# Cross-attention and FFN block kernel: earlier first key load, reordered tail steps, PE filler matmuls around the two whole-tensor scales, regrouped down-projection quantization

A Trainium2 kernel in raw Bass, reviewed for correctness before it was run.

## The reference

~~~python
import numpy as np
import jax
import jax.numpy as jnp
def _softmax(x, axis=-1):
    return jax.nn.softmax(x, axis=axis)
def _gelu(x):
    return jax.nn.gelu(x, approximate=True)
def _silu(x):
    return jax.nn.silu(x)
def _sigmoid(x):
    return jax.nn.sigmoid(x)
def _layernorm(x, axis=-1, eps=1e-05):
    m = jnp.mean(x, axis=axis, keepdims=True)
    v = jnp.var(x, axis=axis, keepdims=True)
    return (x - m) / jnp.sqrt(v + eps)
def _scatter_add(tgt, idx, src, axis=0):
    return tgt.at[idx].add(src)
def _segment_sum(src, seg, n):
    return jax.ops.segment_sum(src, seg, n)
kernel_name = 'mk_xattn_ffn_d1_seqx_r2_3396af'
def setup_inputs(seed: int=0):
    np.random.seed(seed)
    _w = jnp.asarray
    def _rec_inputs():
        import jax
        import jax.numpy as jnp
        _rk = jax.random.key(seed)
        x = -0.000125 + 0.9999 * jax.random.normal(jax.random.fold_in(_rk, 1), (8, 512, 512), jnp.float32)
        _lenS = 512 - jax.random.randint(jax.random.fold_in(_rk, 7), (8,), 0, max(1, 512 // 4) + 1, jnp.int32)
        _lenS2 = 77 - jax.random.randint(jax.random.fold_in(_rk, 8), (8,), 0, max(1, 77 // 4) + 1, jnp.int32)
        _ctx_768P = jax.random.normal(jax.random.fold_in(_rk, 11), (8, 16, 384), jnp.float32)
        _ctx_768c = jax.random.dirichlet(jax.random.fold_in(_rk, 511), 0.3 * jnp.ones((16,), jnp.float32), (8, 77))
        _ctx_768t = jnp.einsum('bsk,bkd->bsd', _ctx_768c, _ctx_768P)
        _ctx_768t = _ctx_768t * jax.lax.rsqrt(jnp.mean(jnp.square(_ctx_768t)) + 1e-12) * 0.953939
        ctx_768 = 0.00272024 + 0.999456 * (_ctx_768t + 0.3 * jax.random.normal(jax.random.fold_in(_rk, 611), (8, 77, 384), jnp.float32))
        return (x, ctx_768)
    x, ctx_768 = _rec_inputs()
    def _L0_xattn_setup():
        import jax, jax.numpy as jnp
        import numpy as np
        QUERY_DIM = 512
        CONTEXT_DIM = 384
        HEADS = 8
        DIM_HEAD = 64
        INNER = HEADS * DIM_HEAD
        key = jax.random.key(seed)
        ks = jax.random.split(key, 7)
        B, S, L = (8, 2048, 77)
        x = jax.random.normal(ks[0], (B, S, QUERY_DIM), dtype=jnp.float32)
        context = jax.random.normal(ks[1], (B, L, CONTEXT_DIM), dtype=jnp.float32)
        Wq = jax.random.normal(ks[2], (QUERY_DIM, INNER), dtype=jnp.float32) * QUERY_DIM ** (-0.5)
        Wk = jax.random.normal(ks[3], (CONTEXT_DIM, INNER), dtype=jnp.float32) * CONTEXT_DIM ** (-0.5)
        Wv = jax.random.normal(ks[4], (CONTEXT_DIM, INNER), dtype=jnp.float32) * CONTEXT_DIM ** (-0.5)
        Wo = jax.random.normal(ks[5], (INNER, QUERY_DIM), dtype=jnp.float32) * INNER ** (-0.5)
        bo = jax.random.normal(ks[6], (QUERY_DIM,), dtype=jnp.float32) * 0.01
        return {'x': x, 'context': context, 'Wq': Wq, 'Wk': Wk, 'Wv': Wv, 'Wo': Wo, 'bo': bo}
    _L0_xattn_all = _L0_xattn_setup()
    _L0_xattn_in = {k: v for k, v in _L0_xattn_all.items() if k in ('Wq', 'Wk', 'Wv', 'Wo', 'bo')}
    del _L0_xattn_all
    def _L0_ffn_setup():
        import jax, jax.numpy as jnp
        import numpy as np
        QMAX = 127.0
        def _ste_round(v):
            return v + jax.lax.stop_gradient(jnp.round(v) - v)
        def _act_fake_quant(x, clip_factor):
            scale = jax.nn.sigmoid(clip_factor) * jnp.max(jnp.abs(x)) / QMAX
            return jnp.clip(_ste_round(x / scale), -QMAX - 1.0, QMAX) * scale
        def _weight_fake_quant(w):
            scale = jnp.max(jnp.abs(w), axis=1, keepdims=True) / QMAX
            return jnp.clip(_ste_round(w / scale), -QMAX - 1.0, QMAX) * scale
        key = jax.random.key(seed)
        k1, k2, k3, k4 = jax.random.split(key, 4)
        B, S, H, I = (8, 4096, 512, 1408)
        return {'x': jax.random.normal(k1, (B, S, H), dtype=jnp.float32), 'clip_x': jnp.full((1,), 4.0, dtype=jnp.float32), 'clip_down': jnp.full((1,), 4.0, dtype=jnp.float32), 'w_gate': jax.random.normal(k2, (I, H), dtype=jnp.float32) * 0.02, 'w_up': jax.random.normal(k3, (I, H), dtype=jnp.float32) * 0.02, 'w_down': jax.random.normal(k4, (H, I), dtype=jnp.float32) * 0.02}
    _L0_ffn_all = _L0_ffn_setup()
    _L0_ffn_in = {k: v for k, v in _L0_ffn_all.items() if k in ('clip_x', 'clip_down', 'w_gate', 'w_up', 'w_down')}
    del _L0_ffn_all
    return {'x': x, 'ctx_768': ctx_768, 'L0_xattn_Wq': _L0_xattn_in['Wq'], 'L0_xattn_Wk': _L0_xattn_in['Wk'], 'L0_xattn_Wv': _L0_xattn_in['Wv'], 'L0_xattn_Wo': _L0_xattn_in['Wo'], 'L0_xattn_bo': _L0_xattn_in['bo'], 'L0_ffn_clip_x': _L0_ffn_in['clip_x'], 'L0_ffn_clip_down': _L0_ffn_in['clip_down'], 'L0_ffn_w_gate': _L0_ffn_in['w_gate'], 'L0_ffn_w_up': _L0_ffn_in['w_up'], 'L0_ffn_w_down': _L0_ffn_in['w_down']}
def reference(x, ctx_768, L0_xattn_Wq, L0_xattn_Wk, L0_xattn_Wv, L0_xattn_Wo, L0_xattn_bo, L0_ffn_clip_x, L0_ffn_clip_down, L0_ffn_w_gate, L0_ffn_w_up, L0_ffn_w_down):
    import jax
    import jax.numpy as jnp
    def _L0_xattn_ref(x, context, Wq, Wk, Wv, Wo, bo):
        import jax, jax.numpy as jnp
        import numpy as np
        QUERY_DIM = 512
        CONTEXT_DIM = 384
        HEADS = 8
        DIM_HEAD = 64
        INNER = HEADS * DIM_HEAD
        B, S, _ = x.shape
        L = context.shape[1]
        scale = DIM_HEAD ** (-0.5)
        q = (x @ Wq).reshape(B, S, HEADS, DIM_HEAD).transpose(0, 2, 1, 3)
        k = (context @ Wk).reshape(B, L, HEADS, DIM_HEAD).transpose(0, 2, 1, 3)
        v = (context @ Wv).reshape(B, L, HEADS, DIM_HEAD).transpose(0, 2, 1, 3)
        attn = jnp.einsum('bhsd,bhld->bhsl', q, k) * scale
        attn = jax.nn.softmax(attn, axis=-1)
        out = jnp.einsum('bhsl,bhld->bhsd', attn, v)
        out = out.transpose(0, 2, 1, 3).reshape(B, S, INNER)
        return out @ Wo + bo
    def _L0_ffn_ref(x, clip_x, clip_down, w_gate, w_up, w_down):
        import jax, jax.numpy as jnp
        import numpy as np
        QMAX = 127.0
        def _ste_round(v):
            return v + jax.lax.stop_gradient(jnp.round(v) - v)
        def _act_fake_quant(x, clip_factor):
            scale = jax.nn.sigmoid(clip_factor) * jnp.max(jnp.abs(x)) / QMAX
            return jnp.clip(_ste_round(x / scale), -QMAX - 1.0, QMAX) * scale
        def _weight_fake_quant(w):
            scale = jnp.max(jnp.abs(w), axis=1, keepdims=True) / QMAX
            return jnp.clip(_ste_round(w / scale), -QMAX - 1.0, QMAX) * scale
        xq = _act_fake_quant(x, clip_x[0])
        gate = jnp.einsum('bsh,ih->bsi', xq, _weight_fake_quant(w_gate))
        up = jnp.einsum('bsh,ih->bsi', xq, _weight_fake_quant(w_up))
        h = _act_fake_quant(jax.nn.silu(gate) * up, clip_down[0])
        return jnp.einsum('bsi,hi->bsh', h, _weight_fake_quant(w_down))
    x = x + _L0_xattn_ref(_layernorm(x, axis=-1), ctx_768, L0_xattn_Wq, L0_xattn_Wk, L0_xattn_Wv, L0_xattn_Wo, L0_xattn_bo)
    x = x + _L0_ffn_ref(_layernorm(x, axis=-1), L0_ffn_clip_x, L0_ffn_clip_down, L0_ffn_w_gate, L0_ffn_w_up, L0_ffn_w_down)
    return x
_drawn_inputs = setup_inputs
def setup_inputs(seed=0):
    import zlib
    import numpy as np
    out = dict(_drawn_inputs(seed))
    spreads = {}
    factors = {'L0_xattn_bo': 4.982}
    for name, (base, spread) in spreads.items():
        noise = np.random.default_rng([zlib.crc32(name.encode()), seed]).standard_normal(out[name].shape)
        drawn = base * np.exp(spread * noise) if base else spread * noise
        out[name] = jnp.asarray(drawn.astype(out[name].dtype))
    for name, factor in factors.items():
        out[name] = (out[name] * factor).astype(out[name].dtype)
    return out
~~~

## The kernel before

This version passed the check below.

Parts that the change does not touch are left out, as marked.

~~~python
import concourse.bass as bass
from concourse import mybir
from contextlib import ExitStack
class Chain:
    def __init__(self, nc, ctx):
        self.nc, self.ctx = nc, ctx
        self.sems, self.count = {}, {}
        self.queue = {k: [] for k in ("pe", "act", "dve", "pool", "sp")}
        self.seen = {k: {} for k in self.queue}
    def add(self, engine, fn, waits=(), sig=None, by=1):
        need = []
        for tok in waits:
            if tok is None:
                continue
            name, value = tok
            if self.seen[engine].get(name, 0) < value:
                self.seen[engine][name] = value
                need.append((self.sems[name], value))
        sem = None
        if sig is not None:
            if sig not in self.sems:
                self.sems[sig] = self.ctx.enter_context(self.nc.semaphore(sig))
# ... lines 23 to 26 left out
        return (sig, self.count[sig]) if sig is not None else None
    def dma(self, engine, out, in_, waits, sig):
        f32, f32r = mybir.dt.float32, mybir.dt.float32r
        out, in_ = (v.bitcast(f32) if v.dtype == f32r else v for v in (out, in_))
        return self.add(engine, lambda e: e.dma_start(out, in_), waits, sig, 16)
    def run(self, engine, e):
        for need, fn, sem, by in self.queue[engine]:
# ... lines 34 to 41 left out
def block_kernel(nc, x, xT, ctxT, Wq, Wk, Wv, Wo, bo, clip_x, clip_h, w_gate, w_up, w_down, out):
    f32, f32r, bf16 = mybir.dt.float32, mybir.dt.float32r, mybir.dt.bfloat16
    ALU, ACT, AX = mybir.AluOpType, mybir.ActivationFunctionType, mybir.AxisListType
    NB, L, H, D, I = 8, 77, 8, 512, 1408
    NT, NI = 32, 11
    HL = H * L
    MAGIC = 12582912.0
    EPS = 1e-5
    DEPTH = 6
    ctx = ExitStack()
    with ctx:
        c = Chain(nc, ctx)
        add, dma = c.add, c.dma
        def sb(stack, name, shape, dt=f32):
            return stack.enter_context(nc.sbuf_tensor(name, shape, dt))
        def dram(name, shape, dt):
            return nc.dram_tensor(name, shape, dt, kind="Internal").ap()
# ... lines 59 to 103 left out
        XR = 9
# ... lines 105 to 119 left out
        UR = 3
        P = sb(late, "P", [128, UR, 640])
        kbd = sb(late, "kbd", [128, 2, 2, 4, 2 * L], f32r)
        qs = sb(late, "qs", [128, 2, 2, 4, 512], f32r)
        RR = 3
# ... lines 125 to 139 left out
        SR = 3
# ... lines 141 to 144 left out
        QO = ctx.enter_context(nc.psum_tensor("QO", [128, 1024], f32))
        SP = ctx.enter_context(nc.psum_tensor("SP", [128, 1024], f32))
        PTP = ctx.enter_context(nc.psum_tensor("PTP", [128, 1024], f32))
        WOP = ctx.enter_context(nc.psum_tensor("WOP", [128, 512], f32))
        MI = ctx.enter_context(nc.psum_tensor("MI", [128, 512], f32))
        state = {"use": 0, "lo": []}
        def three(ps, pairs):
            def fn(e):
                n = len(pairs)
                for i, (lh, ll, rh, rl) in enumerate(pairs):
# ... lines 155 to 159 left out
        def qo_product(pairs_of, width, rows, waits, outs, out_waits):
# ... lines 161 to 163 left out
            free = state["lo"][n - 2] if n >= 2 else None
            t = add("pe", three(bank, pairs_of), [free, *waits], "qo_mm")
            for k, (view, hi, lo) in enumerate(outs(bank)):
                th = add("act", lambda e, a=hi, b=view: e.activation(a, b, ACT.Copy), [t, *out_waits],
# ... lines 168 to 173 left out
        def copy(engine, dst, src, waits, sig):
            if engine == "act":
                return add("act", lambda e: e.activation(dst, src, ACT.Copy), waits, sig)
            return add(engine, lambda e: e.tensor_copy(dst, src), waits, sig)
        def less(engine, dst, a, b, waits, sig):
            return add(engine, lambda e: e.tensor_tensor(dst, a, b.bitcast(f32), ALU.subtract), waits, sig)
        t_wq = dma("sp", wqr[:, :, :], Wq.rearrange("(k p) n -> p k n", p=128), [], "ld_wq")
        t_ctx = dma("sp", ctr[:, :, :], ctxT.rearrange("(k p) n -> p k n", p=128), [], "ld_ctx")
        t_wk = dma("sp", wkr[:, :, :], Wk.rearrange("(k p) n -> p k n", p=128), [], "ld_wk")
        xT_v = xT.rearrange("(k p) n -> p k n", p=128)
        def load_xT(b, waits):
            return dma("sp", xTr[:, :, :], xT_v[:, :, b * 512:(b + 1) * 512], waits, "ld_xT")
        t_xT = {0: load_xT(0, [])}
        t_wv = dma("sp", wvr[:, :, :], Wv.rearrange("(k p) n -> p k n", p=128), [], "ld_wv")
        x_v = x.rearrange("(t p) d -> t p d", p=128)
        t_xn = Tokens()
        def load_xn(n, waits):
            t_xn[n] = dma("sp", xn[:, n % XR, :], x_v[n], waits, f"ld_xn{n % XR}")
        load_xn(0, [])
        t_wo = dma("sp", wor[:, :, :], Wo.rearrange("(k p) n -> p k n", p=128), [], "ld_wo")
        for n in range(1, 4):
            load_xn(n, [])
        t_bo = dma("sp", bob[:, :], bo.partition_broadcast(128), [], "ld_bo")
        dma("act", clips[0:1, 0:1], clip_x.rearrange("(a n) -> a n", a=1), [], "ld_clip")
        t_clip = dma("act", clips[0:1, 1:2], clip_h.rearrange("(a n) -> a n", a=1), [], "ld_clip")
        t_ones = add("pool", lambda e: e.memset(ones[:, :], 1.0), [], "c_one")
        t_kz = add("pool", lambda e: e.memset(kst[:, :, :, :, :].bitcast(f32), 0.0), [], "c_kz")
        t_mh = add("pool", lambda e: e.memset(mhalf[:, :], -0.5), [], "c_mh")
        t_mg = add("pool", lambda e: e.memset(magic[:, :], MAGIC), [], "c_mg")
        t_id = []
        for m in (identF, identB):
            t = add("pool", lambda e, m=m: e.memset(m[:, :], 0.0), [], "c_id")
            t_id.append(add("pool", lambda e, m=m: e.affine_select(
                out=m[:, :], in_=m[:, :], compare_op=ALU.not_equal, fill=1.0, base=0,
                pattern=[[-1, 128]], channel_multiplier=1), [t], "c_id"))
        t_idF, t_idB = t_id
        def colsum(e):
            for k in range(4):
                m = e.matmul(WOP[:, :], ones[:, :], wqr[:, k, :], start=(k == 0), stop=(k == 3))
            return m
        t_cs = add("pe", colsum, [t_ones, t_wq], "wq_sum")
        for k in range(3):
            t = copy("act", cts[:, 0, k, :], ctr[:, k, :], [t_ctx], "sp_hi")
            t_ctxl = less("dve", cts[:, 1, k, :], ctr[:, k, :], cts[:, 0, k, :], [t], "sp_lo")
        for k in range(3):
            t = copy("act", wks[:, 0, k, :], wkr[:, k, :], [t_wk], "sp_hi")
            t_wkl = less("dve", wks[:, 1, k, :], wkr[:, k, :], wks[:, 0, k, :], [t], "sp_lo")
        t_k = {}
        def k_part(half, j):
            s = slice(half * 308, half * 308 + 308)
            w = slice(j * 128, j * 128 + 128)
            b4 = slice(4 * half, 4 * half + 4)
            pairs = [(wks[:, 0, k, w], wks[:, 1, k, w], cts[:, 0, k, s], cts[:, 1, k, s])
                     for k in range(3)]
            last = qo_product(pairs, 308, 128, [t_ctxl, t_wkl], lambda bank: [
                (bank[64 * g:64 * g + 64, :].rearrange("p (b l) -> p b l", b=4),
                 kst[64 * g:64 * g + 64, b4, 0, j, L * g:L * g + L],
                 kst[64 * g:64 * g + 64, b4, 1, j, L * g:L * g + L]) for g in range(2)], [t_kz])
            if j == 3:
                for b0, b1 in ((0, 1), (1, 4)) if half == 0 else ((4, 8),):
                    t = dma("sp", kd[b0:b1].rearrange("b p n -> p b n"),
                            kst[:, b0:b1].rearrange("p b a j n -> p b (a j n)"), list(last), f"st_k{b0}")
                    for b in range(b0, b1):
                        t_k[b] = t
            return last[1]
        t_wql, t_xTs = [], {0: []}
        for m in range(8):
            if m < 4:
                t = add("dve", lambda e, k=m: e.scalar_tensor_tensor(
                    out=wqr[:, k, :], in0=WOP[:, :], scalar=-1.0 / D, in1=wqr[:, k, :],
                    op0=ALU.mult, op1=ALU.add), [t_cs], "wq_c")
            t_kl = k_part(m // 4, m % 4)
            if m < 4:
                t = copy("act", wqs[:, 0, m, :], wqr[:, m, :], [t], "sp_hi")
                t_wql = [less("pool", wqs[:, 1, m, :], wqr[:, m, :], wqs[:, 0, m, :], [t], "wq_lo")]
            elif m < 6:
                for k, eng in ((2 * (m - 4), "dve"), (2 * (m - 4) + 1, "pool")):
                    t = copy("act", xTs[:, 0, k, :], xTr[:, k, :], [t_xT[0]], "xT_hi")
                    t = less(eng, xTs[:, 1, k, :], xTr[:, k, :], xTs[:, 0, k, :], [t], "xT_lo_" + eng)
                    t_xTs[0] = t_xTs[0][-1:] + [t]
        t_c = ("wq_c", 4)
        t_v = Tokens()
        def v_rows(r):
            m = min(128, NB * L - r * 128)
            w = slice(r * 128, r * 128 + m)
            pairs = [(cts[:, 0, k, w], cts[:, 1, k, w], wvs[:, 0, k, :], wvs[:, 1, k, :])
                     for k in range(3)]
            last = qo_product(pairs, 512, m, [t_wvl, t_ctxl], lambda bank: [
                (bank, vst[0:m, r % 2, 0, :], vst[0:m, r % 2, 1, :])], [t_v.get(r - 2)])
            t_v[r] = dma("sp", vd[r * 128:r * 128 + m], vst[0:m, r % 2], list(last), f"st_v{r % 2}")
        t_qh, t_S, t_sub, t_PT, t_PV, t_pl, t_Wo = [Tokens() for _ in range(7)]
        t_kb, t_vb, t_exp, t_norm, t_r8, t_xb, t_x1, t_x1s, t_n2, t_n2s, t_am, t_mv2, t_r2 = [
            Tokens() for _ in range(13)]
        t_bn1, t_qlo, t_oss, t_st2, t_wmx, t_wsc = [Tokens() for _ in range(6)]
        def q_chunk(b, m):
            w = slice(m * 128, m * 128 + 128)
            pairs = [(wqs[:, 0, k, w], wqs[:, 1, k, w], xTs[:, 0, k, :], xTs[:, 1, k, :])
                     for k in range(4)]
            reuse = t_S.get(4 * (b - 2) + 3)
            last = qo_product(pairs, 512, 128, [*t_wql, *t_xTs[b]], lambda bank: [
                (bank, qs[:, b % 2, 0, m, :], qs[:, b % 2, 1, m, :])],
                [reuse, t_wkl, t_ctxl, *t_wql, t_wvl, t_wol])
            t_qlo[b] = last[1]
            t_qh[b, m] = ("qo_mm", c.count["qo_mm"])
        def load_kb(b):
            t_kb[b] = dma("sp", kbd[:, b % 2].rearrange("p a j n -> p (a j n)"), kd[b],
                          [t_k[b], t_S.get(4 * (b - 2) + 3), t_kl], f"ld_kb{b % 2}")
        BLOCKS = [(0, 0), (1, 0), (1, 1), (2, 1), (2, 2), (3, 2), (3, 3), (4, 3)]
        def load_vb(b):
            at = 0
            while at < HL:
                hh, l0, ch, p0 = at // L, at % L, at // 128, at % 128
                n = min(L - l0, 128 - p0)
                blk = BLOCKS.index((ch, hh // 2))
                t = dma("sp", vbd[p0:p0 + n, :, blk, (hh % 2) * 64:(hh % 2) * 64 + 64],
                        vd[b * L + l0:b * L + l0 + n, :, hh * 64:hh * 64 + 64],
                        [t_v[(b * L + L - 1) // 128], t_v[b * L // 128], t_PV.get(b - 1), t_vz], "ld_vb")
                at += n
            t_vb[b] = t
        def S(n):
            b, t = n // 4, n % 4
            w = slice(t * 128, t * 128 + 128)
            def fn(e):
                for j in range(4):
                    o = SP[:, (j // 2) * 512 + (j % 2) * 154:(j // 2) * 512 + (j % 2) * 154 + 154]
                    e.matmul(o, qs[:, b % 2, 0, j, w], kbd[:, b % 2, 0, j, :], start=(j % 2 == 0),
                             stop=False, skip_group_check=True)
                    e.matmul(o, qs[:, b % 2, 0, j, w], kbd[:, b % 2, 1, j, :], start=False,
                             stop=False, skip_group_check=True)
                    m = e.matmul(o, qs[:, b % 2, 1, j, w], kbd[:, b % 2, 0, j, :], start=False,
                                 stop=True, skip_group_check=True)
                return m
            t_S[n] = add("pe", fn, [t_qlo[b], t_kb[b], t_sub.get(n - 1)], "S_mm")
        S4 = SP[:, :].rearrange("p (a c) -> p a c", a=2)[:, :, 0:308].rearrange(
            "p a (h l) -> p a h l", h=4)
        t_mx, t_ag1, t_sum, t_rec = [Tokens() for _ in range(4)]
        def soft_max(n):
            mx = mx8[:, n % 2, :].rearrange("p (a h) -> p a h", a=2)
# ... lines 312 to 333 left out
        def PT(n):
            b, t = n // 4, n % 4
            def fn(e):
                for k in range(5):
                    m = e.transpose(PTP[:, k * 128:k * 128 + 128], P[:, n % UR, k * 128:k * 128 + 128],
# ... lines 339 to 354 left out
        def wo_bank(n):
            return {28: SP[:, 0:512], 29: SP[:, 512:1024], 31: PTP[:, 0:512]}.get(n, WOP[:, :])
        def wo(n):
            b, t = n // 4, n % 4
            w = slice(t * 128, t * 128 + 128)
            free = t_x1.get(n - 1) if n < 28 else (t_sub[31], None, t_x1[27], t_pl[31])[n - 28]
            for j in range(4):
                def fn(e, j=j):
                    e.matmul(wo_bank(n), os_[:, 0, j, w], wos[:, 0, j, :], start=(j == 0), stop=False)
                    e.matmul(wo_bank(n), os_[:, 0, j, w], wos[:, 1, j, :], start=False, stop=False)
# ... lines 365 to 378 left out
        def first_bias(n):
            t_xb[n] = add("pool", lambda e: e.tensor_tensor(xn[:, n % XR, :], xn[:, n % XR, :],
                                                            bob[:, :], ALU.add), [t_bn1[n], t_bo], "xb")
        def residual(n):
            k = n % RR
            t_x1[n] = add("dve", lambda e: e.tensor_tensor(x1[:, k, :], wo_bank(n), xn[:, n % XR, :],
                                                           ALU.add),
                          [t_Wo[n], t_xb[n], t_x1s.get(n - RR), t_n2.get(n - RR)] + t_flat, "x1")
            t_x1s[n] = dma("sp", x1d[n], x1[:, k, :], [t_x1[n]], f"st_x1_{k}")
        def second_stats(n):
            t_st2[n] = add("dve", lambda e: e.bn_stats(out=bn2[:, n % 2, :], in_=x1[:, n % RR, :]),
                           [t_x1[n]], "st2")
# ... lines 391 to 451 left out
        def w_turn(i, n):
            nb = w_row(i)[1]
            dst = [(MIb if k < 8 else PTb)[:, (k if k < 8 else k + 2) * 128:][:, 0:128] for k in range(nb)]
            def fn(e):
                for k in range(nb):
                    m = e.transpose(dst[k], wint[:, k * 128:k * 128 + 128], identB[:, :])
                return m
            t_wt[i] = add("pe", fn, [t_wb[i], t_idB, t_we.get("last")] + ([t_pl[n - 1]] if nb > 8 else []),
                          "w_tr")
        def w_out(i, n):
            nb = w_row(i)[1]
            for src, k0, k1, t in ((PTb[:, 1280:1664], 8, nb, t_PT.get(n) if nb > 8 else None),
                                   (MIb[:, 0:1024], 0, min(nb, 8), None)):
                if k0 < k1:
                    t_we["last"] = add("act", lambda e, src=src, k0=k0, k1=k1: e.activation(
                        wstg[:, i % 2, k0:k1, :], src[:, 0:(k1 - k0) * 128].rearrange("p (k c) -> p k c", c=128),
                        ACT.Copy), [t_wt[i], t, t_ws.get(i - 2)], "w_ev")
            out_ = wgud[:, :, i * 128:i * 128 + 128] if i < 22 else wdd[:, :, (i - 22) * 128:(i - 21) * 128]
            t_ws[i] = dma("sp", out_, wstg[:, i % 2, 0:nb, :], [t_we["last"]], f"st_w{i % 2}")
        for k in range(3):
            t = copy("act", wvs[:, 0, k, :], wvr[:, k, :], [t_wv], "wv_hi")
            t_wvl = less("dve", wvs[:, 1, k, :], wvr[:, k, :], wvs[:, 0, k, :], [t], "wv_lo")
        first_stats(0)
        first_aggr(0)
        first_scale(0)
        t_woh = copy("act", wos[:, 0], wor[:, :, :], [t_wo], "wo_hi")
        t_wol = None
        for m in range(4):
            q_chunk(0, m)
            if m in (1, 2):
                first_stats(m)
                first_aggr(m)
                first_scale(m)
        t_wol = less("pool", wos[:, 1], wor[:, :, :], wos[:, 0], [t_woh], "wo_lo")
        for n in range(3):
            first_bias(n)
        t_pz = add("pool", lambda e: e.memset(P[:, :, HL:640], 0.0), [t_kl], "c_pz")
        load_kb(0)
        t_xT[1] = load_xT(1, t_xTs[0])
        S(0)
        soft_max(0)
        soft_sub(0)
        soft_exp(0)
        soft_sum(0)
        soft_rec(0)
        v_rows(0)
        soft_norm(0)
        load_kb(1)
        v_rows(1)
        for k in range(4):
            split_hi(1, k)
            split_lo(1, k)
        v_rows(2)
        t_sge = add("act", lambda e: e.activation(sge[:, :], clips[:, :], ACT.Exp, scale=-1.0),
                    [t_clip], "sg_e")
        t_sg = add("dve", lambda e: e.tensor_scalar_add(sgp[:, :], sge[:, :], 1.0), [t_sge], "sg_p")
        t_sg = add("dve", lambda e: e.reciprocal(sg[:, :], sgp[:, :]), [t_sg], "sg")
        def attend(s):
            b, t = s // 4, s % 4
            on = {"s": s + 1 < NT, "x": s + 3 < NT, "wo": s >= 5, "n2": s >= 6, "am": s >= 7, "w": 1 <= s < 27,
                  "turn": 2 <= s < 28, "pv": t == 0 and b >= 1}
            big = s - 2 >= 22 and on["turn"]
            def when(key, fn, *args):
                if on[key]:
                    fn(*args)
            def x_in():
                if s + 4 < NT:
                    load_xn(s + 4, [t_x1.get(s + 4 - XR)])
            if s < 26:
                w_load(s)
            if t == 0 and b + 2 < NB:
                t_xT[b + 2] = load_xT(b + 2, t_xTs[b + 1])
            if t == 0:
# ... lines 525 to 528 left out
                when("x", first_scale, s + 3)
                when("wo", wo, s - 5)
                when("wo", residual, s - 5)
                x_in()
                when("w", w_inverse, s - 1)
                when("wo", second_stats, s - 5)
                when("pv", PV, b - 1, 0)
                when("w", w_round, s - 1)
                when("wo", second_aggr, s - 5)
                when("wo", second_scale, s - 5)
                when("pv", PV, b - 1, 1)
                when("s", S, s + 1)
# ... lines 541 to 543 left out
                when("pv", PV, b - 1, 2)
                if big:
                    w_turn(s - 2, s)
                PT(s)
                when("am", largest, s - 7)
                when("s", soft_sum, s + 1)
                when("s", soft_rec, s + 1)
                when("pv", PV, b - 1, 3)
                if 1 <= b < NB:
                    load_vb(b)
                if 1 <= b and b + 1 < NB:
                    load_kb(b + 1)
                if big:
                    w_out(s - 2, s)
                PT_halves(s)
            else:
                if t == 3 and b + 2 < NB:
                    split_lo(b + 2, 3, "dve")
                if s >= 29:
                    when("wo", wo, s - 5)
                    when("wo", residual, s - 5)
                    when("wo", second_stats, s - 5)
                when("s", S, s + 1)
                when("s", soft_max, s + 1)
                when("s", soft_sub, s + 1)
                when("s", soft_exp, s + 1)
                when("am", largest, s - 7)
                when("w", w_top, s - 1)
                when("s", soft_sum, s + 1)
                when("w", w_scale, s - 1)
                when("s", soft_rec, s + 1)
                when("w", w_inverse, s - 1)
                if b + 1 < NB and t < 3:
                    q_chunk(b + 1, t)
                    if t == 2:
                        q_chunk(b + 1, 3)
                when("w", w_round, s - 1)
                if s < 29:
                    when("wo", wo, s - 5)
                    when("wo", residual, s - 5)
                x_in()
                when("x", first_stats, s + 3)
                if s < 29:
                    when("wo", second_stats, s - 5)
                if s == 29:
                    spread_scale()
                if t == 2 and b + 2 < NB:
                    for k in range(4):
                        split_hi(b + 2, k)
                if big:
# ... lines 594 to 598 left out
                when("x", first_aggr, s + 3)
                when("wo", second_aggr, s - 5)
            when("n2", normed, s - 6)
            if s == 0:
# ... lines 603 to 605 left out
            when("s", soft_norm, s + 1)
            more = t == 2 and b + 2 < NB
            if on["turn"] and not big:
                w_turn(s - 2, s)
                w_out(s - 2, s)
            if more:
                for k in range(3):
                    split_lo(b + 2, k)
                when("w", w_integer, s - 1)
            else:
                when("w", w_integer, s - 1)
                if t != 0:
                    when("wo", second_scale, s - 5)
                    when("x", first_scale, s + 3)
                when("x", first_bias, s + 3)
# ... lines 621 to 629 left out
        def spread_scale():
            def fn(e):
                for r in range(4):
                    m = e.matmul(MI[:, r * 128:r * 128 + 128], ones[:, :],
                                 wraw[:, 0, r * 128:r * 128 + 128], start=True, stop=True)
                return m
            t = add("pe", fn, [*t_dgs, t_we["last"]], "sd_mm")
            t_dgs.append(copy("dve", sdb[:, :], MI[:, :], [t], "sdb"))
        for s in range(32):
            attend(s)
            if s == 1:
                gone = [t_v[4], t_v[3]]
                t_flat = [t_v[4], t_v[3], t_wol, ("qo_mm", c.count["qo_mm"])]
                t_vz = add("pool", lambda e: e.memset(vbd[:, :, :, :].bitcast(f32), 0.0),
                           gone + [t_k[0], t_k[1], t_k[4]], "c_vz")
                load_vb(0)
            if s == 28:
# ... lines 647 to 652 left out
            if s == 31:
                gone = [t_S[31], *t_xTs[7], t_ws[24], t_ws[25]]
                t_wgu = dma("sp", wgu[:, :], wgud.rearrange("p k n -> p (k n)"), gone, "ld_wgu")
        t_sdb = t_dgs[-1]
        wo(27)
        normed(26)
        residual(27)
        second_stats(27)
        PV(7, 0)
        second_aggr(27)
        second_scale(27)
        PV(7, 1)
        PV(7, 2)
        largest(25)
        PV(7, 3)
        largest(26)
        for n in range(28, NT):
            wo(n)
            normed(n - 1)
            residual(n)
            second_stats(n)
            second_aggr(n)
            second_scale(n)
            if n > 28:
                largest(n - 2)
        largest(30)
        normed(31)
        largest(31)
        add("act", lambda e: e.activation(warm[:, :], sge[:, :], ACT.Silu), [t_sge], "warm")
        def whole_scale(which, src, waits):
            a = add("dve", lambda e: e.reduce_max(gcol[:, which:which + 1], src, AX.X), waits, "g_col")
            a = add("pe", lambda e: e.transpose(MI[0:1, 0:128], gcol[:, which:which + 1], identF[:, :]),
                    [a, t_sdb], "g_tr")
            a = add("dve", lambda e: e.reduce_max(gtop[:, which:which + 1], MI[0:1, 0:128], AX.X),
                    [a], "g_top")
            a = add("dve", lambda e: e.tensor_scalar(gsc[:, which, 0:1], gtop[:, which:which + 1],
                                                     sg[:, which:which + 1], 1.0 / 127.0, ALU.mult,
                                                     ALU.mult), [a, t_sg], "g_s")
            a = add("dve", lambda e: e.reciprocal(gsc[:, which, 1:2], gsc[:, which, 0:1]), [a], "g_s")
            a = add("pe", lambda e: e.matmul(MI[:, 256:258], ones[0:1, :], gsc[:, which, :],
                                             start=True, stop=True), [a], "g_mm")
            return copy("dve", g2[:, which, :], MI[:, 256:258], [a], "g_out")
        t_nl = {}
        def load_n2(b, waits):
            for tt in range(4):
                t_nl[b, tt] = dma("sp", n2b[:, b % 2, tt, :], n2d[4 * b + tt], waits, f"ld_n2b{b % 2}{tt}")
        for b in range(2):
            load_n2(b, [t_S[31], *t_xTs[7]] + [t_n2s[4 * b + tt] for tt in range(4)])
        t_g1 = whole_scale(0, amx[:, :], [("amx", c.count["amx"])])
        flown = [t_x1s[n] for n in range(28, 32)] + [t_n2s[n] for n in range(28, 32)]
        t_wdl = dma("sp", wd[:, :, :], wdd, flown + [t_g1, t_sdb, t_ws[24], t_ws[25]], "ld_wd")
        PB = PTP[:, :].bitcast(bf16)
        t_q1, t_q2, t_qt, t_nT, t_g, t_u, t_sil, t_h, t_hm = [Tokens() for _ in range(9)]
        t_qd = Tokens()
        t_xy = Tokens()
        def quant_y(b, tt):
            v = n2b[:, b % 2, tt, :]
            if b == 0 and tt % 2 == 0:
                t_xy[4 * b + tt] = add("dve", lambda e: e.tensor_scalar(
                    v, v, g2[:, 0, 1:2], MAGIC, ALU.mult, ALU.add), [t_nl[b, tt], t_g1], "x_y0")
            else:
                t_xy[4 * b + tt] = add("act", lambda e: e.activation(
                    v, v, ACT.Identity, bias=magic[:, :], scale=g2[:, 0, 1:2]), [t_nl[b, tt], t_g1], "x_y")
        def quant_top(b, tt):
            n = 4 * b + tt
# ... lines 718 to 724 left out
        def turn(b, tt, engine="act"):
            n = 4 * b + tt
            def fn(e):
                for k in range(4):
                    m = e.transpose(PB[:, (n % 2) * 1024 + k * 128:(n % 2) * 1024 + k * 128 + 128],
                                    qb[:, tt, k * 128:k * 128 + 128], identB[:, :])
                return m
            t_qt[n] = add("pe", fn, [t_qd[n], t_nT.get(n - 2)], "x_tr")
            t_nT[n] = copy(engine, nT[:, b % 2, :, tt * 128:tt * 128 + 128],
                           PB[:, (n % 2) * 1024:(n % 2) * 1024 + 512].rearrange("p (k c) -> p k c", k=4),
                           [t_qt[n], t_u.get((b - 2) * NI + NI - 1)] + flown,
                           "x_T_" + engine)
        def ffn(b, ic):
# ... lines 738 to 741 left out
            def prod(ps, col):
                def fn(e):
                    for k in range(4):
                        m = e.matmul(ps, wv_[:, k, col:col + 128], nT[:, b % 2, k, :], start=(k == 0),
                                     stop=(k == 3))
                    return m
                return fn
            t_g[n] = add("pe", prod(gp, ic * 128), [t_nT[4 * b + 2], t_nT[4 * b + 3], t_wgu, t_sil.get(n - 2)], "g_mm1")
            t_u[n] = add("pe", prod(up, I + ic * 128), [t_h.get(n - 2)], "u_mm")
            t_sil[n] = add("act", lambda e: e.activation(sil[:, n % SR, :], gp, ACT.Silu,
                                                         scale=fsc[:, ic:ic + 1]),
# ... lines 753 to 757 left out
            t_hm[n] = add("dve", lambda e: e.tensor_reduce(hmx[:, n:n + 1], hv, AX.X, ALU.max,
                                                           apply_absolute_value=True), [t_h[n]], "hmx")
        t_sp = Tokens()
        for tt in (0, 2, 1, 3):
            quant_y(0, tt)
# ... lines 763 to 768 left out
        for tt in (2, 3):
            quant_low(0, tt)
        t_fs = add("dve", lambda e: e.tensor_scalar_mul(fsc[:, :], wsc[:, 0:22], g2[:, 0, 0:1]),
                   [t_g1], "fsc")
        for tt in range(4):
            turn(0, tt, "dve" if tt == 3 else "act")
        for b in range(NB):
            for ic in range(NI):
                ffn(b, ic)
                if b + 1 < NB and ic in (0, 2, 4, 6):
                    quant_y(b + 1, ic // 2)
                    quant_top(b + 1, ic // 2)
                    quant_low(b + 1, ic // 2)
                if b + 1 < NB and ic in (3, 5, 7, 9):
                    turn(b + 1, (ic - 3) // 2)
            if b + 2 < NB:
                load_n2(b + 2, [t_q1[4 * b + 3]] + [t_n2s[4 * (b + 2) + tt] for tt in range(4)])
            if b < 2:
                t_sp[b] = dma("sp", hd[b], h[:, b, :, :].rearrange("p k n -> p (k n)"),
                              [t_h[b * NI + NI - 1]], f"st_h{b}")
        t_g2 = whole_scale(1, hmx[:, :], [("hmx", c.count["hmx"])])
        t_sds = add("dve", lambda e: e.tensor_scalar_mul(sdb[:, :], sdb[:, :], g2[:, 1, 0:1]),
                    [t_g2, t_sdb], "sds")
        hq = wgu[:, :].rearrange("p (r k n) -> p r k n", r=2, k=NI)
        xo = n2b[:, :, :, :].rearrange("p a t n -> p (a t) n")
        out_v = out.rearrange("(t p) d -> t p d", p=128)
        order = [2, 3, 4, 5, 6, 7, 0, 1]
        where = {b: b % DEPTH for b in range(2, 8)}
        where[0], where[1] = 2, 3
        t_back, t_hy, t_hq, t_dn, t_om, t_oa, t_xl1, t_os = [Tokens() for _ in range(8)]
        def load_x1(m):
            n = 4 * order[m // 4] + m % 4
            t_xl1[m] = dma("sp", xo[:, m % 4, :], x1d[n],
                           [t_oa.get(m - 4), t_x1s[n], t_q1[31]], f"ld_x1b{m % 4}")
        for m in range(4):
            load_x1(m)
        parts_of, done = {}, {}
        def quant_h(i, p):
            b = order[i]
            k0, k1 = parts_of[i][p]
            hv = h[:, where[b], k0:k1, :]
            qv = hq[:, i % 2, k0:k1, :]
            if i == 0 and p % 3 == 0:
                a = add("dve", lambda e: e.tensor_scalar(hv, hv, g2[:, 1, 1:2], MAGIC, ALU.mult, ALU.add),
                        [t_g2], "h_y0")
            else:
                a = add("act", lambda e: e.activation(hv, hv, ACT.Identity, bias=magic[:, :],
                                                      scale=g2[:, 1, 1:2]),
                        [t_g2] + ([t_back[b]] if b < 2 else []), "h_y")
            a = add("dve", lambda e: e.tensor_scalar(qv, hv, -MAGIC, 127.0, ALU.add, ALU.min),
                    [a, t_dn.get(4 * (i - 2) + 3)], "h_q")
            done[i, p] = add("dve", lambda e: e.tensor_scalar_max(qv, qv, -128.0), [a], "h_q2")
            if p == len(parts_of[i]) - 1 and i in (0, 1):
                t_back[i] = dma("sp", h[:, where[i], :, :].rearrange("p k n -> p (k n)"), hd[i],
                                [a, t_sp[i]], f"ld_h{i}")
        def down_part(i, tt, p):
            m = 4 * i + tt
            ps = (QO, SP)[tt // 2][:, (m % 2) * 512:(m % 2) * 512 + 512]
            k0, k1 = parts_of[i][p]
            def fn(e):
                for k in range(k0, k1):
                    mm = e.matmul(ps, hq[:, i % 2, k, tt * 128:tt * 128 + 128], wd[:, k, :],
                                  start=(k == 0), stop=(k == NI - 1))
                return mm
            t_dn[m] = add("pe", fn, [done[i, p], t_wdl, t_om.get(m - 4)], "dn_mm")
        def down_out(i, tt):
            m = 4 * i + tt
            n = 4 * order[i] + tt
            ps = (QO, SP)[tt // 2][:, (m % 2) * 512:(m % 2) * 512 + 512]
            t_dn[m] = ("dn_mm", c.count["dn_mm"]) if i else t_dn[m]
            so = 4 + m % 4
            t_om[m] = add("dve", lambda e: e.tensor_tensor(xo[:, so, :], ps, sdb[:, :], ALU.mult),
                          [t_dn[m], t_sds, t_os.get(m - 4), t_q1[31]], "o_m")
            t_oa[m] = add("pool", lambda e: e.tensor_tensor(xo[:, so, :], xo[:, so, :], xo[:, m % 4, :],
                                                            ALU.add), [t_om[m], t_xl1[m]], "o_a")
            t_os[m] = dma("sp", out_v[n], xo[:, so, :], [t_oa[m]], f"st_o{m % 4}")
            if m + 4 < NT:
                load_x1(m + 4)
        for i in range(NB):
            parts_of[i] = [(k, k + 1) for k in range(NI)] if i == 0 else [(0, 3), (3, 6), (6, 9),
                                                                                  (9, 11)]
        for p in range(NI):
            quant_h(0, p)
        for p in range(NI):
            for tt in range(4):
                down_part(0, tt, p)
        for i in range(NB):
            for tt in range(4):
                if i + 1 < NB:
                    quant_h(i + 1, tt)
                if i > 0:
                    for p in range(4):
                        down_part(i, tt, p)
                down_out(i, tt)
        every = [(k, v) for k, v in c.count.items() if k.startswith("st_")]
        c.add("sp", lambda e: None, every)
        block = ctx.enter_context(nc.Block())
        @block.sync
        def _(e):
            c.run("sp", e)
        @block.gpsimd
        def _(e):
            c.run("pool", e)
        @block.scalar
        def _(e):
            c.run("act", e)
        @block.vector
# ... lines 876 to 878 left out
        def _(e):
            c.run("pe", e)
def kernel(**inputs):
    import numpy as np
# ... lines 883 to 896 left out
    args = [nc.dram_tensor(k, a.shape, mb.dt.from_np(a.dtype), kind="ExternalInput").ap()
            for k, a in arrays.items()]
    args.append(nc.dram_tensor("out_0", (4096, 512), mb.dt.float32, kind="ExternalOutput").ap())
# ... lines 900 to 903 left out
~~~

## The change

The change shortens the stalls in the kernel's serial stretches. The key block for batch 0 is fetched as soon as it has been stored, and the last attention steps run the softmax before the output projection. Small filler matmuls keep the PE clock warm while the two global quantization scales are computed. The second quantization moves most of its first pass to ScalarE and prepares block 1 before block 0's outputs are drained.

~~~diff
--- before.py
+++ after.py
@@ -217,9 +217,9 @@
             t_ctxl = less("dve", cts[:, 1, k, :], ctr[:, k, :], cts[:, 0, k, :], [t], "sp_lo")
         for k in range(3):
             t = copy("act", wks[:, 0, k, :], wkr[:, k, :], [t_wk], "sp_hi")
             t_wkl = less("dve", wks[:, 1, k, :], wkr[:, k, :], wks[:, 0, k, :], [t], "sp_lo")
-        t_k = {}
+        t_k, t_kb = {}, Tokens()
         def k_part(half, j):
             s = slice(half * 308, half * 308 + 308)
             w = slice(j * 128, j * 128 + 128)
             b4 = slice(4 * half, 4 * half + 4)
@@ -234,8 +234,11 @@
                     t = dma("sp", kd[b0:b1].rearrange("b p n -> p b n"),
                             kst[:, b0:b1].rearrange("p b a j n -> p b (a j n)"), list(last), f"st_k{b0}")
                     for b in range(b0, b1):
                         t_k[b] = t
+                    if b0 == 0:
+                        t_kb[0] = dma("sp", kbd[:, 0].rearrange("p a j n -> p (a j n)"), kd[0],
+                                      [t, t_ctxl], "ld_kb0")
             return last[1]
         t_wql, t_xTs = [], {0: []}
         for m in range(8):
             if m < 4:
@@ -261,10 +264,10 @@
             last = qo_product(pairs, 512, m, [t_wvl, t_ctxl], lambda bank: [
                 (bank, vst[0:m, r % 2, 0, :], vst[0:m, r % 2, 1, :])], [t_v.get(r - 2)])
             t_v[r] = dma("sp", vd[r * 128:r * 128 + m], vst[0:m, r % 2], list(last), f"st_v{r % 2}")
         t_qh, t_S, t_sub, t_PT, t_PV, t_pl, t_Wo = [Tokens() for _ in range(7)]
-        t_kb, t_vb, t_exp, t_norm, t_r8, t_xb, t_x1, t_x1s, t_n2, t_n2s, t_am, t_mv2, t_r2 = [
-            Tokens() for _ in range(13)]
+        t_vb, t_exp, t_norm, t_r8, t_xb, t_x1, t_x1s, t_n2, t_n2s, t_am, t_mv2, t_r2 = [
+            Tokens() for _ in range(12)]
         t_bn1, t_qlo, t_oss, t_st2, t_wmx, t_wsc = [Tokens() for _ in range(6)]
         def q_chunk(b, m):
             w = slice(m * 128, m * 128 + 128)
             pairs = [(wqs[:, 0, k, w], wqs[:, 1, k, w], xTs[:, 0, k, :], xTs[:, 1, k, :])
@@ -485,9 +488,8 @@
         t_wol = less("pool", wos[:, 1], wor[:, :, :], wos[:, 0], [t_woh], "wo_lo")
         for n in range(3):
             first_bias(n)
         t_pz = add("pool", lambda e: e.memset(P[:, :, HL:640], 0.0), [t_kl], "c_pz")
-        load_kb(0)
         t_xT[1] = load_xT(1, t_xTs[0])
         S(0)
         soft_max(0)
         soft_sub(0)
@@ -558,21 +560,22 @@
                 PT_halves(s)
             else:
                 if t == 3 and b + 2 < NB:
                     split_lo(b + 2, 3, "dve")
-                if s >= 29:
-                    when("wo", wo, s - 5)
-                    when("wo", residual, s - 5)
-                    when("wo", second_stats, s - 5)
                 when("s", S, s + 1)
                 when("s", soft_max, s + 1)
                 when("s", soft_sub, s + 1)
                 when("s", soft_exp, s + 1)
                 when("am", largest, s - 7)
                 when("w", w_top, s - 1)
                 when("s", soft_sum, s + 1)
                 when("w", w_scale, s - 1)
+                if s >= 29:
+                    wo(s - 5)
+                    residual(s - 5)
                 when("s", soft_rec, s + 1)
+                if s >= 29:
+                    second_stats(s - 5)
                 when("w", w_inverse, s - 1)
                 if b + 1 < NB and t < 3:
                     q_chunk(b + 1, t)
                     if t == 2:
@@ -678,20 +681,29 @@
         largest(30)
         normed(31)
         largest(31)
         add("act", lambda e: e.activation(warm[:, :], sge[:, :], ACT.Silu), [t_sge], "warm")
+        def keep_clock(n):
+            def fn(e):
+                for _ in range(n):
+                    m = e.matmul(WOP[:, 0:128], ones[:, :], ones[:, :], start=True, stop=True)
+                return m
+            add("pe", fn)
         def whole_scale(which, src, waits):
+            keep_clock(20 if which == 0 else 8)
             a = add("dve", lambda e: e.reduce_max(gcol[:, which:which + 1], src, AX.X), waits, "g_col")
             a = add("pe", lambda e: e.transpose(MI[0:1, 0:128], gcol[:, which:which + 1], identF[:, :]),
                     [a, t_sdb], "g_tr")
+            keep_clock(4)
             a = add("dve", lambda e: e.reduce_max(gtop[:, which:which + 1], MI[0:1, 0:128], AX.X),
                     [a], "g_top")
             a = add("dve", lambda e: e.tensor_scalar(gsc[:, which, 0:1], gtop[:, which:which + 1],
                                                      sg[:, which:which + 1], 1.0 / 127.0, ALU.mult,
                                                      ALU.mult), [a, t_sg], "g_s")
             a = add("dve", lambda e: e.reciprocal(gsc[:, which, 1:2], gsc[:, which, 0:1]), [a], "g_s")
             a = add("pe", lambda e: e.matmul(MI[:, 256:258], ones[0:1, :], gsc[:, which, :],
                                              start=True, stop=True), [a], "g_mm")
+            keep_clock(10)
             return copy("dve", g2[:, which, :], MI[:, 256:258], [a], "g_out")
         t_nl = {}
         def load_n2(b, waits):
             for tt in range(4):
@@ -786,10 +798,8 @@
             if b < 2:
                 t_sp[b] = dma("sp", hd[b], h[:, b, :, :].rearrange("p k n -> p (k n)"),
                               [t_h[b * NI + NI - 1]], f"st_h{b}")
         t_g2 = whole_scale(1, hmx[:, :], [("hmx", c.count["hmx"])])
-        t_sds = add("dve", lambda e: e.tensor_scalar_mul(sdb[:, :], sdb[:, :], g2[:, 1, 0:1]),
-                    [t_g2, t_sdb], "sds")
         hq = wgu[:, :].rearrange("p (r k n) -> p r k n", r=2, k=NI)
         xo = n2b[:, :, :, :].rearrange("p a t n -> p (a t) n")
         out_v = out.rearrange("(t p) d -> t p d", p=128)
         order = [2, 3, 4, 5, 6, 7, 0, 1]
@@ -807,9 +817,9 @@
             b = order[i]
             k0, k1 = parts_of[i][p]
             hv = h[:, where[b], k0:k1, :]
             qv = hq[:, i % 2, k0:k1, :]
-            if i == 0 and p % 3 == 0:
+            if i == 0 and p == 0:
                 a = add("dve", lambda e: e.tensor_scalar(hv, hv, g2[:, 1, 1:2], MAGIC, ALU.mult, ALU.add),
                         [t_g2], "h_y0")
             else:
                 a = add("act", lambda e: e.activation(hv, hv, ACT.Identity, bias=magic[:, :],
@@ -848,14 +858,19 @@
             parts_of[i] = [(k, k + 1) for k in range(NI)] if i == 0 else [(0, 3), (3, 6), (6, 9),
                                                                                   (9, 11)]
         for p in range(NI):
             quant_h(0, p)
+            if p == 0:
+                t_sds = add("dve", lambda e: e.tensor_scalar_mul(sdb[:, :], sdb[:, :], g2[:, 1, 0:1]),
+                            [t_g2, t_sdb], "sds")
         for p in range(NI):
             for tt in range(4):
                 down_part(0, tt, p)
+        for p in range(4):
+            quant_h(1, p)
         for i in range(NB):
             for tt in range(4):
-                if i + 1 < NB:
+                if 0 < i and i + 1 < NB:
                     quant_h(i + 1, tt)
                 if i > 0:
                     for p in range(4):
                         down_part(i, tt, p)
~~~

## The check

The check is the build for the chip, then a run in the instruction-level simulator with its race detector on. The run must end, and the outputs must be finite and agree with the reference within bounds. The ways it can end:

A. it passes
B. a data race: two accesses to the same memory (SBUF, PSUM or DRAM) that nothing orders, a PSUM bank conflict among them
C. a semaphore race: a wait that different increments can meet, or an increment or clear that is not ordered with a wait and can change what the wait sees
D. deadlock or hang: instructions wait on each other for ever, whether the build finds the cycle, the simulator stops, or the run times out
E. NaN or inf turns up in an output or on the way
F. wrong values: finite, but they differ from the reference by more than the check allows
G. a read of memory that was never written or still holds another tile's data, or an access out of bounds
H. the build refuses the kernel: no space, an operand or instruction that the hardware rules do not allow, or a check of the builder such as low-precision accumulation
I. the chip stops the program with an error

## The review, before the run

**PSUM bank WOP (least trusted).** `keep_clock` writes `WOP[:, 0:128]` through `add("pe", fn)`, which has no waits. It is safe only if PE program order already places it after every reader of WOP.

- `wo_bank(n)` maps 28 and 29 to SP and 31 to PTP. Everything else falls through to `WOP[:, :]`, so `wo(30)` writes WOP.
- `residual(30)` on DVE reads `wo_bank(30)`, all 512 columns of WOP, and signals `t_x1[30]`.
- The `free` token for the last four tiles is `(t_sub[31], None, t_x1[27], t_pl[31])[n - 28]`. `wo(30)` waits for `t_x1[27]`. `wo(31)` waits for `t_pl[31]`, the PTP evacuation. Neither involves `t_x1[30]`.
- After `wo(31)`, the next PE entry is `keep_clock(20 if which == 0 else 8)` at the head of `whole_scale(0, ...)`. The calls between them (`largest(30)`, `normed(31)`, `largest(31)`, the warm activation and `load_n2` among them) show no PE work.
- The first PE instruction ordered after `residual(30)` is the `g_tr` transpose. It waits on `g_col`, a later DVE instruction. The 20 filler matmuls sit in front of that wait.

So 20 PE writes to WOP and one DVE read of WOP are unordered. In the old version the first PE instruction after `wo(31)` was that `g_tr` transpose, which carries the wait and writes MI. The Trainium skill's PSUM page says PE and VectorE on the same bank and quadrant must be separated by a semaphore, and that the hardware does not arbitrate. `wo(31)` takes some time, so the read may often win, but nothing guarantees it. If the read loses, columns 0..127 of x1 tile 30 become 128.0 plus x and bias.

**Other filler calls.** `keep_clock(4)` and `keep_clock(10)` follow PE instructions that waited on DVE work later than `residual(30)`, so they are safe. The visible FFN and down code uses QO, SP and PTP, though the lines defining `gp` and `up` are hidden. `ones` is initialised at the start.

**kbd loaded early.** `kbd` lives in the `late` allocation over startup buffers. The wait changes from `t_kl` (all eight k parts) to `[t, t_ctxl]`.
- `t` is the store of `kd[0]`. It depends on part 3 and, through it, on `t_ctxl` and `t_wkl`, so the raw `ctr` and `wkr` are finished.
- If `kbd[:, 0]` lay over `wks`, parts 4..7 would still be reading it. The layout is hidden, so this is a second suspicion, also of class B.
- The DRAM read of `kd[0]` follows its store. Semaphore `ld_kb0` still counts 16 first, and the next increment, from `load_kb(2)`, waits on S(3).

**Tail order, s = 29..31.** PE runs S(s+1) before wo(s-5), and DVE runs soft_max and soft_sub before residual(s-5). `wo(24..26)` waits `t_x1[n-1]`, already queued. At s = 31 the S calls are off, but wo(26) and residual(26) still run. `x1` reuse waits `t_n2[n-3]`, queued earlier. `bn2` reuse is covered by `second_stats(n)` waiting `t_x1[n]`, the signal of a DVE add queued after `second_aggr(n-2)`. No cycle appears.

**Second quantization.** `quant_h(1, 0..3)` now precedes `down_out(0, ·)`.
- `hq[:, 1]` has no earlier down-projection reader, since `t_dn.get(-1)` is empty. The `wgu` bytes beneath it are finished because of `t_g2`.
- `t_back[1]` refills slot 3 after the last `h_q` read of that slot and after `t_sp[1]`.
- The guard `0 < i` avoids quantizing block 1 twice, and `quant_h(2, ·)` still waits `t_dn[3]`.
- `t_sds` is created at p == 0, before any `down_out` uses it.
- Moving parts 3, 6 and 9 to ScalarE keeps the same scale and MAGIC formula.

**Build and numerics.** The filler output has 128 fp32 columns, inside one bank, with start and stop set. `add` with no signal returns None, which nobody uses. No new numeric path feeds an output.

Chances: A 5%, B 88%, C 1%, D 1%, E 0.5%, F 3%, G 1%, H 0.5%, I 0%.

Forecast: B

## The result

The version failed with a data race.

~~~text
PsumBankConflict: PSUM bank conflict (core 0): DVE READ(WOP) and the earlier PE WRITE(WOP) both use PSUM bank 6, partitions 0-31, and nothing orders them: the earlier instruction is PE instruction #1765 and engine DVE is only synchronized with PE instructions through #1749. Two engines may not access one 2048-byte PSUM bank within the same 32-partition quadrant at the same time, reads included and whether or not their bytes overlap (here partitions 0-127 on PE and 0-127 on DVE): the bank is one single-ported RAM per partition and the hardware does not arbitrate. On trn2 the NEFF runs to completion and NRT reports TRAINIUM_NC_ERROR_TYPE_PSUM_COLLISION (NRT_EXEC_COMPLETED_WITH_ERR, code 1004), a colliding read can return corrupted data and a colliding Activation or DVE write is mostly dropped; measured for every pairing of a PE write, an Activation read or write and a DVE read or write in one block, clean across quadrants and across banks. Order the two with a semaphore wait, or put them on different banks. (neuron-cc's scheduler fences such pairs, in a pass concourse does not run; Tile serializes the accesses to each PSUM bank.)
Prior Instruction I-6666 :  PE Matmult out=[dt.float32@WOP_set:[[512, 128], [1, 128]]] in=[dt.float32@ones_set:[[128, 128], [1, 128]], dt.float32@ones_set:[[128, 128], [1, 128]]] start_tensor_calc=True stop_tensor_calc=True tile_size=(128, 128) tile_position=(0, 0) 
Current Instruction I-3707 : DVE TensorTensor wait:S[st_x1_0]>=160 out=[dt.float32@x1_set:[[1536, 128], [1, 512]]] in=[dt.float32@WOP_set:[[512, 128], [1, 512]], dt.float32@xn_set+1536:[[4608, 128], [1, 512]]] op=AluOpType.add  update:S[x1]++1
  Fi
~~~

## The repair

A later version passed the same check. Against the failing version:

~~~diff
--- before.py
+++ after.py
@@ -681,19 +681,19 @@
         largest(30)
         normed(31)
         largest(31)
         add("act", lambda e: e.activation(warm[:, :], sge[:, :], ACT.Silu), [t_sge], "warm")
         def keep_clock(n):
             def fn(e):
                 for _ in range(n):
                     m = e.matmul(WOP[:, 0:128], ones[:, :], ones[:, :], start=True, stop=True)
                 return m
-            add("pe", fn)
+            add("pe", fn, [t_x1[30]])
         def whole_scale(which, src, waits):
             keep_clock(20 if which == 0 else 8)
             a = add("dve", lambda e: e.reduce_max(gcol[:, which:which + 1], src, AX.X), waits, "g_col")
             a = add("pe", lambda e: e.transpose(MI[0:1, 0:128], gcol[:, which:which + 1], identF[:, :]),
                     [a, t_sdb], "g_tr")
             keep_clock(4)
             a = add("dve", lambda e: e.reduce_max(gtop[:, which:which + 1], MI[0:1, 0:128], AX.X),
                     [a], "g_top")
             a = add("dve", lambda e: e.tensor_scalar(gsc[:, which, 0:1], gtop[:, which:which + 1],
~~~

## Why

The fault is an unguarded PE write into WOP. `keep_clock` issues `e.matmul(WOP[:, 0:128], ones[:, :], ones[:, :], start=True, stop=True)` through `add("pe", fn)`. That call passes no waits, so only the order of PE's own queue places the fillers.

The last reader of WOP in the attention tail is `residual(30)`. `wo_bank` sends tiles 28 and 29 to SP and tile 31 to PTP, so tile 30 falls through to `WOP[:, :]`. `residual(30)` reads all 512 columns on DVE and signals `x1`.

On PE the visible order is `wo(30)`, `wo(31)`, then the 20 fillers at the head of `whole_scale(0, ...)`, then the `g_tr` transpose. From `(t_sub[31], None, t_x1[27], t_pl[31])[n - 28]`, `wo(30)` waits for `t_x1[27]` and `wo(31)` for `t_pl[31]`. Neither makes PE wait for `residual(30)`. The `g_tr` transpose does, through `g_col`, which DVE runs later than `residual(30)`, but the fillers stand before it.

The message fits this tile and no other:

- The PE instruction has `ones` as both operands and 128 output columns of WOP, which is the filler.
- The DVE add writes x1 slot 0, so n is a multiple of 3. It reads `xn_set+1536`, and 1536 / 512 = 3, so n % 9 is 3. That leaves 3, 12, 21 or 30.
- Its wait is `S[st_x1_0]>=160`, ten stores of 16. Slot 0 is stored for n = 0, 3, ..., 27, which is ten stores, so n is 30.

DVE is synchronized with PE only through #1749, and the filler is #1765. The wait on `t_Wo[30]` orders the read after `wo(30)`'s matmuls, but nothing orders the filler after the read. The tool names the filler as the earlier instruction. The add was also gated on the store of x1 tile 27, a wait that no PE entry shown carries.

Before the change this hole did no harm. The first visible PE work after `wo(31)` was the transpose, which already waited on `g_col` and wrote MI.

The repair is the single line `add("pe", fn, [t_x1[30]])`. `t_x1[30]` is signalled by the DVE add itself, so PE cannot start any filler until that read has completed. In the code shown, PE had waited for nothing later than `t_x1[27]` on that semaphore, so `seen` does not drop the new wait at the first call. Later calls find the value already seen and add no second wait. Tile 31 needs no such wait, because it was read from PTP. This is a true ordering of reader before writer and does not merely silence the check.

The repaired version passed the same check with everything else in the change kept. The earlier load of `kbd` with `[t, t_ctxl]`, the new order for s >= 29, the moved `t_sds`, and the regrouped `quant_h` calls therefore did not have to change for the check to pass. The filler counts 20, 8, 4 and 10 also stayed.

The evidence does not settle which of the fillers is #1765, since part of `wo` is left out. It also does not show whether the failing version would have finished with wrong values, because the race was reported first. Writing the fillers to a bank with no pending reader would be another way out, not run.

## On a chip

It can fail there too. The Trainium skill's PSUM page says the hardware does not arbitrate a PE write against a VectorE read of one bank and quadrant: when the two collide, the run ends with status 1004 and colliding reads mostly return wrong data. By the code, a filler that lands before the read without colliding replaces columns 0 to 127 of WOP with 128.0, so x1 tile 30 would be wrong with no collision at all; no chip run is shown.

## The review in hindsight

The review named the fault, the tile and the letter. The deciding step was to read the `wo_bank` map and the four-entry `free` tuple together. That showed tile 30 still in WOP, with the `free` waits of `wo(30)` and `wo(31)` not covering its reader: "Neither involves `t_x1[30]`." The review then placed the fillers before the first PE instruction that does wait: "The 20 filler matmuls sit in front of that wait."

One remark was a guess about timing, which the review itself hedged with "but nothing guarantees it": "`wo(31)` takes some time, so the read may often win". The tool calls the filler the earlier instruction, and the DVE add carries a wait on the store of x1 tile 27. The code shows that wait as `t_x1s.get(n - RR)` in `residual`. It delays the reader, and no PE entry shown carries it, so the remark weighed only one side.

The second suspicion, that `kbd[:, 0]` might lie over `wks`, was not the cause. The repaired version keeps that load as it was and passes with the race detector on.

## What to carry to other kernels

Filler or warm-up matmuls write real PSUM, so treat each one as a new writer of its bank and find that bank's reads and writes on every other engine, before and after it, the last reader first of all. When a call has an empty wait list, check that an earlier instruction on the same queue already waits for that reader; a wait that follows it in the queue does not help. Where the last tiles of a loop are spread over several banks, work out which tile is the last to use each bank, and take the wait from that tile's reader.
